# A change to a kernel

A Trainium2 kernel in raw Bass. Each change is traced through the code before it is run; then its result is given, and at the end why.

## The inputs

From the reference program:

~~~python
kernel_name = 'mk_macaron_d2_jaxref_r8_a1fea6'
~~~

The reference program's inputs, by name, type and shape:

~~~text
L0_attn_x: float32 [2, 1024, 128]
L0_attn_Wq: float32 [128, 128]
L0_attn_bq: float32 [128]
L0_attn_Wk: float32 [128, 128]
L0_attn_bk: float32 [128]
L0_attn_Wv: float32 [128, 1024]
L0_attn_bv: float32 [1024]
L0_attn_gamma: float32 [128]
L0_attn_beta: float32 [128]
L0_ffn_W_r: float32 [128, 128]
L0_ffn_W_k: float32 [128, 128]
L0_ffn_W_v: float32 [128, 128]
L0_ffn_mu_r: float32 [128]
L0_ffn_mu_k: float32 [128]
L1_attn_Wq: float32 [128, 128]
L1_attn_Wk: float32 [128, 128]
L1_attn_Wv: float32 [128, 128]
L1_attn_Wbeta: float32 [8, 128]
L1_attn_bbeta: float32 [8]
L1_attn_Walpha: float32 [8, 128]
L1_attn_balpha: float32 [8]
L1_attn_Wo: float32 [128, 128]
L1_attn_bo: float32 [128]
L1_ffn_Wr: float32 [128, 16]
L1_ffn_br: float32 [16]
L1_ffn_W1: float32 [16, 128, 128]
L1_ffn_b1: float32 [16, 128]
L1_ffn_g1: float32 [16, 128]
L1_ffn_be1: float32 [16, 128]
L1_ffn_W2: float32 [16, 128, 128]
L1_ffn_b2: float32 [16, 128]
~~~

## The kernel

This version passes the check below. Parts that the changes do not touch are left out, as marked.

~~~python
from contextlib import ExitStack
import concourse.bass as bass
from concourse import mybir
F32 = mybir.dt.float32
BF16 = mybir.dt.bfloat16
I32 = mybir.dt.int32
ACT = mybir.ActivationFunctionType
ALU = mybir.AluOpType
AX = mybir.AxisListType
P = 128
B, S = 2, 1024
NT = B * S // P
TB = NT // B
NH, DK = 8, 16
NE = 16
# ... lines 16 to 18 left out
CLOCK_FILL = 28
PAD = 8
# ... lines 21 to 30 left out
for _name, _n in (("ident", P), ("causal", P), ("blocks", P), ("rank", NE), ("quarter", 4), ("ones", P), ("head", NH), ("tiles", 32), ("tile", 1), ("pick", 8)):
# ... lines 32 to 40 left out
def build(nc, A):
    with ExitStack() as ctx:
        def sb(name, shape, dt=F32):
            return ctx.enter_context(nc.sbuf_tensor(name, shape, dt))
        def sem(name):
            return ctx.enter_context(nc.semaphore(name))
        x = sb("x", [P, NT, P])
        xl = sb("xl", [P, NT, P])
        xt = sb("xt", [P, B, PAD + S])
# ... lines 50 to 55 left out
        bvs = sb("bvs", [P, P])
# ... lines 57 to 75 left out
        ps = ctx.enter_context(nc.psum_tensor("ps", [P, 8, 512], F32))
        scratch = nc.dram_tensor("att_parts", [B, 2, NH, 3, DK, S], BF16, kind="Internal").ap()
# ... lines 78 to 82 left out
        def wc(name):
            a, n = WCOLS[name]
            return w[:, a:a + n]
        def cc(name):
            a, n = CCOLS[name]
            return cst[:, a:a + n]
# ... lines 89 to 91 left out
        def arena_f(at, *shape):
            n = 1
            for d in shape:
                n *= d
            v = arena[:, at:at + n]
            names = "abcd"[:len(shape)]
            if len(shape) == 1:
                return v
            return v.rearrange("p (" + " ".join(names) + ") -> p " + " ".join(names),
                               **{k: d for k, d in zip(names, shape)})
        def route_f(at, *shape):
            n = 1
            for d in shape:
                n *= d
            v = route[:, at:at + n]
            names = "abcd"[:len(shape)]
            if len(shape) == 1:
                return v
            return v.rearrange("p (" + " ".join(names) + ") -> p " + " ".join(names),
                               **{k: d for k, d in zip(names, shape)})
# ... lines 112 to 119 left out
        s_x = [sem(f"x_loaded{half}") for half in range(B)]
# ... lines 121 to 125 left out
        s_set = sem("constants_set")
# ... lines 127 to 131 left out
        s_wvs = sem("summed_wv_ready")
        class Steps:
            def __init__(self, eng, s):
                self.eng, self.s, self.n = eng, s, 0
# ... lines 136 to 141 left out
            def advance(self, chain):
                if chain.last:
                    self.eng.wait_ge(self.s, chain.last)
                chain.last = next(chain.steps, None)
                return chain.last is None
            def finish(self, chain):
                while not self.advance(chain):
                    pass
# ... lines 150 to 154 left out
        class Chain:
            def __init__(self, steps):
                self.steps, self.last = steps, 0
        def keep_clock(pe, bank, n):
            for _ in range(n):
                pe.matmul(ps[:, bank, :], zerob[:, 0:P], zerob[:, :], start=True, stop=True)
        def bc(ap, shape):
            return ap.to_broadcast(shape)
        class Norm:
            stat = sem("norm_stats")
# ... lines 165 to 172 stand in the diff
        nmr = small[:, 1, 0:NT]
        mean = small[:, 2, 0:NT]
        def rsqrt(vs, out, v, n, at=12, ti=0):
            y, t, hv = small[:, at, 0:n], small[:, at + 1, 0:n], small[:, at + 2, 0:n]
# ... lines 177 to 184 left out
        def norm_vector_stats(dve, vs, n, half, double, apply=True):
# ... lines 186 to 214 left out
        def norm_scalar_apply(act, n, half):
            act.wait_ge(n.stat, n.stats[half] + 1)
            for t in range(TB * half + 1, TB * (half + 1), 2):
                ins = nc.scalar.activation(xl[:, t, :], x[:, t, :], ACT.Identity, bias=nmr[:, t:t + 1],
                                           scale=rstd[:, t:t + 1])
            ins.then_inc(n.xl_a, 1)
        def norm_tensor(pe, n, half):
            pe.wait_ge(n.xl_v, n.applied[half] + 1)
            pe.wait_ge(n.xl_a, n.applied[half] + 1)
            for g in range(2):
# ... lines 225 to 231 stand in the diff
                ready(g)
                if i:
                    pe.wait_ge(Raw.xt, 2 * i)
                for j in range(4):
                    ins = pe.transpose(ps[:, 6 + g, j * P:(j + 1) * P], x[:, TB * b + 4 * g + j, :], cc("ident"))
                ins.then_inc(Raw.tp, 1)
        def raw_scalar(act, i, b):
            for g in range(2):
                act.wait_ge(Raw.tp, 2 * i + g + 1)
                nc.scalar.activation(xt[:, b, PAD + 512 * g:PAD + 512 * (g + 1)], ps[:, 6 + g, :], ACT.Copy).then_inc(Raw.xt, 1)
        def xt_out(half, g, permuted):
            if permuted:
# ... lines 244 to 272 stand in the diff
            k, r, v = sem("f_k"), sem("f_r"), sem("f_v")
            relu, ka, rs = sem("f_relu"), sem("f_relu_squared"), sem("f_gate")
            done, added = sem("f_gated"), sem("f_x_added")
            def __init__(self, before, places, k_banks, r_banks, v_banks):
                self.before = before
                self.banks = {"k": k_banks, "r": r_banks, "v": v_banks}
                self.xd, self.xr, self.xk = ([arena_f(places[b][i], S) for b in range(B)] for i in range(3))
                self.relu_, self.ka_, self.gate_, self.t_ = (
                    [arena_f(places[q // 2][i] + 512 * (q % 2), 512) for q in range(2 * B)] for i in range(3, 7))
            def bank(self, name, q):
                return ps[:, self.banks[name][q % 2], :]
        def ffn_vector_mix(dve, vs, n, f, half):
            dve.wait_ge(n.xt_a, n.turned[half] + 1)
            dve.wait_ge(n.xt_v, n.turned[half] + 1)
            cur, prev = xt[:, half, PAD:PAD + S], xt[:, half, PAD - 1:PAD - 1 + S]
            vs.step(nc.vector.tensor_tensor(f.xd[half], cur, prev, ALU.subtract))
            nc.vector.scalar_tensor_tensor(out=f.xk[half], in0=f.xd[half], scalar=wc("mu_k"), in1=prev,
                                           op0=ALU.mult, op1=ALU.add).then_inc(f.mixed, 1)
            nc.vector.scalar_tensor_tensor(out=f.xr[half], in0=f.xd[half], scalar=wc("mu_r"), in1=prev,
                                           op0=ALU.mult, op1=ALU.add).then_inc(f.mixed, 1)
        def ffn_tensor_k(pe, f, half):
            for q in (2 * half, 2 * half + 1):
                pe.wait_ge(f.mixed, f.before + 2 * half + 1)
                if half:
                    pe.wait_ge(f.relu, f.before + q - 1)
                at = 512 * (q % 2)
                pe.matmul(f.bank("k", q), wc("ffn_k"), f.xk[half][:, at:at + 512], start=True, stop=True).then_inc(f.k, 1)
        def ffn_tensor_r(pe, f, half):
            for q in (2 * half, 2 * half + 1):
                pe.wait_ge(f.mixed, f.before + 2 * half + 2)
                if f.banks["r"] == f.banks["k"]:
                    pe.wait_ge(f.relu, f.before + q + 1)
                elif half:
                    pe.wait_ge(f.rs, f.before + q - 1)
                for j in range(4):
                    at = 512 * (q % 2) + j * P
                    ins = pe.matmul(f.bank("r", q)[:, j * P:(j + 1) * P], f.xr[half][:, at:at + P], wc("ffn_r"),
                                    start=True, stop=True)
                ins.then_inc(f.r, 1)
        def ffn_tensor_v(pe, f, half):
            for q in (2 * half, 2 * half + 1):
                pe.wait_ge(f.ka, f.before + q + 1)
                if f.banks["v"] == f.banks["r"]:
                    pe.wait_ge(f.rs, f.before + q + 1)
                elif half:
                    pe.wait_ge(f.done, f.before + q - 1)
                for j in range(4):
                    ins = pe.matmul(f.bank("v", q)[:, j * P:(j + 1) * P], f.ka_[q][:, j * P:(j + 1) * P], wc("ffn_v"),
                                    start=True, stop=True)
                ins.then_inc(f.v, 1)
# ... lines 323 to 344 left out
        NQ = 4
        a_qs = arena_b(0, B, NH, S)
        a_ks = arena_b(8192, B, NH, S)
# ... lines 348 to 355 stand in the diff
        a_nmr = arena_f(30784, NQ, 4)
        a_nmj = arena_f(30800, NQ, 4)
        a_nmb = arena_b(30816, 2, 48)
        a_nmt = arena_b(30864, 2, P)
        a_rd = arena_f(30992, 4, 4)
        class a:
            raw, f32 = sem("a_qk_product"), sem("a_qk_float")
            p1, r1, p2, p3 = sem("a_part1"), sem("a_rest1"), sem("a_part2"), sem("a_part3")
            vps, v = sem("a_values_product"), sem("a_values")
            stored = [sem(f"a_parts_stored{i}") for i in range(2 * B)]
# ... lines 366 to 371 stand in the diff
            ot_a, ot_v = sem("a_out_by_scalar"), sem("a_out_by_vector")
            otp, done = sem("a_out_turned"), sem("a_out_normalised")
        HEADS = [(b, h) for b in range(B) for h in range(NH)]
        NO = 2 * len(HEADS) // NQ
# ... lines 376 to 381 stand in the diff
        for o in range(NO):
            for k in range(32):
# ... lines 384 to 389 left out
        RING_FIRST = turn_at[0] + 4
# ... lines 391 to 393 left out
        def ring_upto(n):
            return min(len(ring), RING_FIRST + (n * (len(ring) - RING_FIRST) + RING_OVER - 1) // RING_OVER)
        def score_bank(n):
            return n % 3 if n < FREE_FROM else (n - FREE_FROM) % 4
# ... lines 398 to 476 stand in the diff
                sp.wait_ge(a.mpu, turn_at[o] + 1)
# ... lines 478 to 495 stand in the diff
                        pe.matmul(ps[:, bank, :], a_qs[0:96, b, h, j * P:(j + 1) * P],
                                  a_ks[0:96, b, h, keys * 512:(keys + 1) * 512], start=True, stop=True).then_inc(a.mp, 1)
                    else:
                        pe.wait_ge(a.nm, o + 1)
                        pe.wait_ge(a.mpu, u - 2)
                        pe.transpose(ps[0:48, bank, 0:64].bitcast(BF16), a_nmb[:, o % 2, :], identb[:, :])\
                            .then_inc(a.mp, 1)
                    done.ring += 1
            def scores(n):
                o, i, h4 = n // 32, n % 32 // 4, n % 4
                b, h0, half = octet(o)
                if n % 32 == 0:
                    pe.wait_ge(a.nmrow[o % 2], 16 * NQ * (o // 2 + 1))
# ... lines 509 to 512 left out
                pe.matmul(ps[:, score_bank(n), :], a_ks[0:99, b, h0 + h4, i * P:(i + 1) * P],
                          a_qs[0:99, b, h0 + h4, half * 512:(half + 1) * 512], start=True, stop=True).then_inc(a.st, 1)
# ... lines 515 to 524 left out
            def turn_out(o):
                pe.wait_ge(a.ot_v if o % 2 else a.ot_a, o // 2 + 1)
                at = 512 * (o % 2)
# ... lines 528 to 537 stand in the diff
                for h4 in range(4):
                    scores(4 * step + h4)
                    ring_units(ring_upto(4 * step + h4 + 1))
# ... lines 541 to 547 left out
        def att_vector(dve, vs, between, in_last_octet):
# ... lines 549 to 555 left out
            def ring_units(upto):
                while done.ring < upto:
# ... lines 558 to 570 left out
                    else:
                        if o >= 2:
                            dve.wait_ge(a.nmrow[o % 2], 16 * NQ * (o // 2))
# ... lines 574 to 583 left out
            def out_add(o):
# ... lines 585 to 588 left out
                nc.vector.tensor_tensor(
                    a_tmp[:, half, :, :].rearrange("p h (j g) -> p j h g", j=4), v[:, :, :, 0:DK],
                    bc(a_rd[:, :, :].unsqueeze(3), [P, 4, NQ, DK]), ALU.mult).then_inc(a.done, 1)
# ... lines 592 to 606 left out
        def att_scalar(act, between):
            for i in range(2 * B):
                act.wait_ge(a.stored[i], 48)
            for n in range(NSC):
                o, step = n // 32, n // 4
                between(act, n)
                if n % 64 == 38:
# ... lines 614 to 616 left out
                    nc.scalar.activation(a_ot[:, 0:512], ps[:, 4, :], ACT.Copy).then_inc(a.ot_a, 1)
# ... lines 618 to 622 left out
        def att_pool_negmax(pool, gs):
            for o in range(NO):
# ... lines 625 to 627 left out
                nm, r1 = a_nmj[:, :, :], a_nmr[:, :, :]
                parts = a_nmb[:, o % 2, :].rearrange("p (h i j) -> p i h j", h=NQ, i=3)
# ... lines 630 to 681 left out
        class Moe:
# ... lines 683 to 685 left out
            turned, pick = sem("e_bases_turned"), sem("e_tile_one_hot")
# ... lines 687 to 691 left out
            def __init__(self, i, b, n, banks):
                self.i, self.b, self.n = i, b, n
                self.logit_bank, self.count_bank = banks
                self.sent, self.bias, self.brow = self.rows_sent[b], self.got[b], self.rows_got[b]
                self.turn = i // B + 1
                self.all_sent = 16 * 2 * TB * (i // B + 1)
        class t:
            xg = [sem(f"t_rows_loaded{g}") for g in range(NGR)]
            xt, xtc = sem("t_rows_turned"), sem("t_rows_in")
# ... lines 701 to 864 left out
        def moe_tensor(pe, pair, between):
# ... lines 866 to 876 left out
            def hidden(u):
# ... lines 878 to 884 left out
                at = [pe.snap(r, min_val=0, max_val=(NE - 1) * P) for r in regs]
# ... lines 886 to 901 left out
            def out(u):
# ... lines 903 to 907 left out
                regs, at = where.pop(u)
# ... lines 909 to 933 left out
        def moe_scalar(act, pair, between):
# ... lines 935 to 949 left out
            def gelu(u):
# ... lines 951 to 954 left out
                for j in range(tiles_in(g)):
                    k = 4 * g + j
                    ins = nc.scalar.activation(t_a[:, u % 2, j * P:(j + 1) * P], ps[:, TURN_BANK, j * P:(j + 1) * P], ACT.Gelu,
                                               bias=r_sel[m.b][:, 1, k:k + 1], scale=r_sel[m.b][:, 0, k:k + 1])
# ... lines 959 to 971 left out
            def store(u):
# ... lines 973 to 1026 left out
        NG = 2 * NH
# ... lines 1028 to 1047 left out
        FRONT_BANKS = [(4, 5, 6, 7), (6, 7)]
        class l:
            tables = sem("l_rope_tables")
            sums, centred, swapped = sem("l_weight_sums"), sem("l_weights_centred"), sem("l_weights_swapped")
            tp, xt = sem("l_x_turned"), sem("l_x_in")
# ... lines 1053 to 1058 left out
            vps, vp = sem("l_v_products"), sem("l_values_spread")
# ... lines 1060 to 1064 left out
        def front_bank(b, kind, i):
            banks = FRONT_BANKS[b]
# ... lines 1067 to 1075 left out
        def lin_weight(name):
            a0 = WCOLS["lin_qkvab"][0]
            at, n = {"q": (0, P), "k": (P, P), "v": (2 * P, P), "ab": (3 * P, NG)}[name]
            return w[:, a0 + at:a0 + at + n]
        def lin_tensor_sums(pe):
            a0, r0 = WCOLS["lin_qkvab"][0], WCOLS["router"][0]
            pe.matmul(ps[:, 0, 0:3 * P + NG], cc("ones"), w[:, a0:a0 + 3 * P + NG], start=True, stop=True)
            pe.matmul(ps[:, 0, 400:400 + NE], cc("ones"), w[:, r0:r0 + NE], start=True, stop=True).then_inc(l.sums, 1)
        def lin_vector_centre(dve):
            dve.wait_ge(l.sums, 1)
            for at, n, a0 in ((0, 3 * P + NG, WCOLS["lin_qkvab"][0]), (400, NE, WCOLS["router"][0])):
                nc.vector.scalar_tensor_tensor(out=w[:, a0:a0 + n], in0=ps[:, 0, at:at + n], scalar=-1.0 / P, in1=w[:, a0:a0 + n],
                                               op0=ALU.mult, op1=ALU.add).then_inc(l.centred, 1)
# ... lines 1089 to 1096 left out
        class LinTensor:
            def __init__(self, pe, b, m):
                self.pe, self.b, self.m = pe, b, m
# ... lines 1100 to 1113 left out
            def ab(self):
                bank = self.bank("ab", 0)
                self.pe.wait_ge(l.xt, 2 * self.b + 2)
# ... lines 1117 to 1127 left out
            def cum(self):
# ... lines 1129 to 1132 left out
                self.pe.matmul(ps[:, bank, 64:128], cc("ones"), ln, start=True, stop=True).then_inc(l.cum, 1)
            def q(self, i):
                bank = self.bank("q", i)
                g = i // 2
                self.pe.matmul(ps[:, bank, :], l_wp[0][:, :] if i % 2 else lin_weight("q"),
                               xt[:, self.b, PAD + 512 * g:PAD + 512 * (g + 1)], start=True, stop=True).then_inc(l.qp, 1)
# ... lines 1139 to 1144 left out
            def v(self, g):
# ... lines 1146 to 1149 left out
                ins.then_inc(l.vps, 1)
# ... lines 1151 to 1164 left out
            def scores(self, t):
                T = TB * self.b + t
# ... lines 1167 to 1176 left out
            def values(self, t):
                T = TB * self.b + t
                g, at = T // 4, (t % 4) * P
# ... lines 1180 to 1185 left out
                for par in range(2):
                    for i in range(4):
                        ins = self.pe.matmul(ps[32 * i:32 * i + 32, 4 + g % 2, at:at + P], l_vp[:, T, 2 * i + par, :],
                                             l_as[T % 2][:, 2 * i + par, :], start=False, stop=(par == 1))
                ins.then_inc(l.o, 1)
# ... lines 1191 to 1197 stand in the diff
                                         start=False, stop=(j == 3))
                ins.then_inc(l.done, 1)
# ... lines 1200 to 1264 left out
        class LinScalar:
            def __init__(self, act, b):
                self.act, self.b = act, b
            def x_in(self, g):
                self.act.wait_ge(l.tp, 2 * self.b + g + 1)
                nc.scalar.activation(xt[:, self.b, PAD + 512 * g:PAD + 512 * (g + 1)], ps[:, front_bank(self.b, "turn", g), :],
                                     ACT.Copy).then_inc(l.xt, 1)
# ... lines 1272 to 1283 left out
            def decay_spread(self):
                self.act.wait_ge(l.dqs, self.b + 1)
                nc.scalar.activation(l_ot[self.b].rearrange("p t (h d) -> p t h d", h=NH),
                                     bc(l_dq[self.b].unsqueeze(3), [P, TB, NH, DK]), ACT.Copy).then_inc(l.dqr, 1)
            def q_in(self, g):
                self.act.wait_ge(l.qd, 2 * self.b + g + 1)
                for i in range(4):
                    nc.scalar.activation(l_qm[self.b][:, i, 512 * g:512 * (g + 1)], l_qt[self.b][:, 512 * g:512 * (g + 1)], ACT.Copy,
                                         scale=cc("quarter")[:, i:i + 1]).then_inc(l.qm, 1)
# ... lines 1293 to 1314 left out
        class LinVector:
            def __init__(self, dve, vs, b):
                self.dve, self.vs, self.b = dve, vs, b
                self.ts = slice(TB * b, TB * (b + 1))
# ... lines 1319 to 1363 left out
            def v(self, g):
# ... lines 1365 to 1370 left out
                dst = l_vp[:, ts, :, :].rearrange("p t (i two) d -> p t i two d", two=2)
# ... lines 1372 to 1375 left out
            def states(self):
# ... lines 1377 to 1387 left out
                for t in range(TB - 1):
                    T = TB * b + t
# ... lines 1390 to 1394 left out
            def mask(self, t):
                T = TB * self.b + t
# ... lines 1397 to 1399 left out
                nc.vector.tensor_tensor(
                    l_as[T % 2], ps[:, 2 * (t % 2):2 * (t % 2) + 2, :].rearrange("p k (m t) -> p (k m) t", m=4),
                    bc(cc("causal").unsqueeze(1), [P, NH, P]), ALU.mult).then_inc(l.as_, 1)
# ... lines 1403 to 1413 left out
        def lin_vector(dve, vs, m, n, after, m5):
# ... lines 1415 to 1430 left out
            norms = Chain(norm_vector_stats(dve, vs, n, 1, False, False))
# ... lines 1432 to 1460 left out
            norms = Chain(norm_vector_stats(dve, vs, after, 0, False))
# ... lines 1462 to 1481 left out
            l1.add(1)
            dve.wait_ge(l.y, 4)
# ... lines 1484 to 1490 stand in the diff
        n5 = Norm((10, 11), (8, 9))
        m3 = [Moe(b, b, n3, ((0, 1), (6, 7))[b]) for b in range(B)]
# ... lines 1493 to 1495 left out
        def _(sp):
            for g in range(4):
                sp.dma_start(x[:, 4 * g:4 * g + 4, :],
                             A["x"].rearrange("(t p) d -> p t d", p=P)[:, 4 * g:4 * g + 4, :]).then_inc(s_x[g // 2], 16)
# ... lines 1500 to 1502 left out
            sp.dma_start(arena_f(28672, NH * P), A["wv"]).then_inc(s_wv, 16)
            sp.dma_start(w1[:, :, :], A["w1"].rearrange("e c f -> c e f")).then_inc(s_mix, 16)
            sp.dma_start(w2[:, :, :], A["w2"].rearrange("e c f -> c e f")).then_inc(s_mix, 16)
            sp.dma_start(b1[:, :], A["b1"]).then_inc(s_mix, 16)
# ... lines 1507 to 1518 stand in the diff
                sp.dma_start(rows_in[b].rearrange("(p j) c -> p (j c)", p=P)[:, 0:15 * 256].rearrange("p (a b) -> p a b", b=256),
                             bc(zerof[:, :].unsqueeze(1), [P, 15, 256])).then_inc(s_clean, 16)
# ... lines 1521 to 1525 left out
            for i, parts in enumerate((b1p, b2p)):
                sp.dma_start(bias_parts[:, i], parts[:, :, :]).then_inc(s_b1row, 16)
            sp.wait_ge(n2.stat, n2.stats[1] + 1)
            for k in range(2):
                sp.dma_start(l_rope[:, k, :], A["consts"][:, CTOTAL + 2 * S * k:CTOTAL + 2 * S * (k + 1)]).then_inc(l.tables, 16)
# ... lines 1531 to 1537 left out
        def out_bias_parts(steps):
            bo, rest = rc("bo")[0:96], route_f(0, P)[0:96]
            parts = [arena_b(31360 + P // 2 * i, P)[0:96] for i in range(3)]
# ... lines 1541 to 1545 left out
            steps.step(nc.gpsimd.tensor_copy(bo3[0:1], parts[0][0:1]))
            steps.step(nc.gpsimd.tensor_copy(bo3[32:33], parts[1][32:33]))
            nc.gpsimd.tensor_copy(bo3[64:65], parts[2][64:65]).then_inc(s_set, 1)
        @block.gpsimd
        def _(pool):
# ... lines 1551 to 1556 stand in the diff
            nc.gpsimd.tensor_copy(onesb[:, :], cc("ones")).then_inc(s_set, 1)
# ... lines 1558 to 1568 stand in the diff
            nc.gpsimd.memset(l_vp[:, :, :, :], 0.0).then_inc(l.vp, 1)
            moe_pool_fetch(pool, m3[0])
            moe_pool_fetch(pool, m3[1])
            moe_pool_send(pool, m5[0])
# ... lines 1573 to 1578 stand in the diff
                norm_tensor(pe, n2, 0)
            if step == 56:
                ffn_tensor_k(pe, f2, 0)
            if step == 58:
                ffn_tensor_r(pe, f2, 0)
            if step == 60:
                ffn_tensor_v(pe, f2, 0)
        def scalar_in_attention(act, p):
# ... lines 1587 to 1594 left out
            if p == NSC:
                norm_scalar_apply(act, n3, 0)
        def vector_between(vs):
# ... lines 1598 to 1603 stand in the diff
                    vs.finish(stats)
            return between
        def vector_in_last_octet(dve, vs, add):
            norm_vector_xt(dve, n2, 0)
            ffn_vector_mix(dve, vs, n2, f2, 0)
# ... lines 1609 to 1612 left out
        def centre_experts(dve, vs):
# ... lines 1614 to 1624 left out
            nc.vector.tensor_tensor(b1p[:, 2, :], b1r[:, :], b1p[:, 1, :], ALU.subtract).then_inc(s_b1, 1)
            vs.step(nc.vector.tensor_copy(b2p[:, 0, :], b2[:, :]))
            vs.step(nc.vector.tensor_tensor(b2r[:, :], b2[:, :], b2p[:, 0, :], ALU.subtract))
            vs.step(nc.vector.tensor_copy(b2p[:, 1, :], b2r[:, :]))
            nc.vector.tensor_tensor(b2p[:, 2, :], b2r[:, :], b2p[:, 1, :], ALU.subtract).then_inc(s_b1, 1)
# ... lines 1630 to 1643 stand in the diff
                .then_inc(s_wvs, 1)
            ffn_vector_add(dve, vs, f0, 0)
            vs.finish(Chain(norm_vector_stats(dve, vs, n1, 0, True)))
            ffn_vector_add(dve, vs, f0, 1)
# ... lines 1648 to 1658 stand in the diff
            for _ in range(10):
                vs.advance(norms)
            vs.finish_both(norms, Chain(moe_vector_gap(dve, vs, m3[0])))
            ffn_vector_mix(dve, vs, n2, f2, 1)
            vs.finish(Chain(moe_vector_slots(dve, vs, m3[0])))
# ... lines 1664 to 1675 left out
            vs.finish(Chain(moe_vector_slots(dve, vs, m5[1])))
# ... lines 1677 to 1679 left out
            moe_vector_tiles(dve, vs, m5, behind_m5)
# ... lines 1681 to 1700 stand in the diff
            norm_scalar_xt_both(act, n2, 1)
# ... lines 1702 to 1719 left out
        def _(pe):
            pe.wait_ge(s_set, 2)
# ... lines 1722 to 1734 stand in the diff
            ins.then_inc(s_get, 1)
# ... lines 1736 to 1747 stand in the diff
            keep_clock(pe, FILL_BANK, 6)
            norm_tensor(pe, n2, 1)
            moe_tensor_count(pe, m3[0])
            keep_clock(pe, FILL_BANK, 10)
            ffn_tensor_k(pe, f2, 1)
# ... lines 1753 to 1802 left out
    half = DK // 2
# ... lines 1804 to 1842 left out
~~~

## The check

Each version is built for the chip and then run in the instruction-level simulator with its race detector on. The run must end, and the outputs must be finite and agree with the reference within bounds. A version can fail by a data race, a semaphore race, a deadlock, NaN or inf, wrong values, a read of memory that it has not written, or a refusal by the build. The simulator fills memory that was never written with NaN and refuses most reads of bytes that still belong to an earlier tile. The race detector takes semaphore waits and drains, with what follows from them, as order. Queue order serves between TensorE's matmuls and transposes, except in the row-tile case below; on another engine it does not order a compute instruction's write after an earlier compute instruction's read, whatever the distance. It also counts as data races, when nothing orders them, two engines on one PSUM bank and 32-partition quadrant, reads included; two matmuls from different row tiles of one tiling mode into one bank and quadrant; and two Pool instructions in which different Q7 cores both read or both write the same 16 partitions, the cores being counted from each operand's start partition. A wait on an engine's compute instruction covers its earlier compute instructions. Most reads of SBUF or PSUM bytes last written under another tensor's name are refused, padding included.

## Change 1, to the kernel above

~~~diff
--- before.py
+++ after.py
@@ -165,8 +165,8 @@
             xl_v, xl_a = sem("norm_xl_by_vector"), sem("norm_xl_by_scalar")
             tp = sem("norm_turned")
             xt_v, xt_a = sem("norm_xt_by_vector"), sem("norm_xt_by_scalar")
-            def __init__(self, stats, applied=(0, 0), turned=(0, 0)):
-                self.stats, self.applied, self.turned = stats, applied, turned
+            def __init__(self, stats, applied=(0, 0), turned=(0, 0), banks=((6, 7), (6, 7))):
+                self.stats, self.applied, self.turned, self.banks = stats, applied, turned, banks
         class Raw:
             tp, xt = sem("raw_turned"), sem("raw_in")
         rstd = small[:, 0, 0:NT]
@@ -225,7 +225,7 @@
                 if n.turned[half]:
                     pe.wait_ge(n.xt_a if g == 0 else n.xt_v, n.turned[half])
                 for j in range(4):
-                    ins = pe.transpose(ps[:, 6 + g, j * P:(j + 1) * P], xl[:, TB * half + 4 * g + j, :], cc("ident"))
+                    ins = pe.transpose(ps[:, n.banks[half][g], j * P:(j + 1) * P], xl[:, TB * half + 4 * g + j, :], cc("ident"))
                 ins.then_inc(n.tp, 1)
         def raw_tensor(pe, i, b, ready):
             for g in range(2):
@@ -244,29 +244,28 @@
                 v = xt[:, half, PAD:PAD + S].rearrange("c (j r) -> c j r", j=8)[:, :, 64 * g:64 * g + 64]
                 return v
             return xt[:, half, PAD + 512 * g:PAD + 512 * (g + 1)]
-        def norm_xt_in(g, permuted):
-            if permuted:
-                return ps[:, 6 + g, :].rearrange("c (r j) -> c j r", j=8)
-            return ps[:, 6 + g, :]
+        def norm_xt_in(n, half, g, permuted):
+            turned = ps[:, n.banks[half][g], :]
+            return turned.rearrange("c (r j) -> c j r", j=8) if permuted else turned
         def norm_scalar_xt(act, n, half, permuted=False, affine=False):
             act.wait_ge(n.tp, 2 * n.turned[half] + 1)
             if affine:
-                ins = nc.scalar.activation(xt_out(half, 0, permuted), norm_xt_in(0, permuted), ACT.Identity,
+                ins = nc.scalar.activation(xt_out(half, 0, permuted), norm_xt_in(n, half, 0, permuted), ACT.Identity,
                                            bias=wc("beta"), scale=wc("gamma"))
             else:
-                ins = nc.scalar.activation(xt_out(half, 0, permuted), norm_xt_in(0, permuted), ACT.Copy)
+                ins = nc.scalar.activation(xt_out(half, 0, permuted), norm_xt_in(n, half, 0, permuted), ACT.Copy)
             ins.then_inc(n.xt_a, 1)
         def norm_scalar_xt_both(act, n, half):
             norm_scalar_xt(act, n, half)
             act.wait_ge(n.tp, 2 * n.turned[half] + 2)
-            nc.scalar.activation(xt_out(half, 1, False), norm_xt_in(1, False), ACT.Copy).then_inc(n.xt_v, 1)
+            nc.scalar.activation(xt_out(half, 1, False), norm_xt_in(n, half, 1, False), ACT.Copy).then_inc(n.xt_v, 1)
         def norm_vector_xt(dve, n, half, permuted=False, affine=False):
             dve.wait_ge(n.tp, 2 * n.turned[half] + 2)
             if affine:
-                ins = nc.vector.tensor_scalar(xt_out(half, 1, permuted), norm_xt_in(1, permuted), wc("gamma"),
+                ins = nc.vector.tensor_scalar(xt_out(half, 1, permuted), norm_xt_in(n, half, 1, permuted), wc("gamma"),
                                               wc("beta"), ALU.mult, ALU.add)
             else:
-                ins = nc.vector.tensor_copy(xt_out(half, 1, permuted), norm_xt_in(1, permuted))
+                ins = nc.vector.tensor_copy(xt_out(half, 1, permuted), norm_xt_in(n, half, 1, permuted))
             ins.then_inc(n.xt_v, 1)
         class Ffn:
             mixed = sem("f_mixed")
@@ -348,8 +347,9 @@
         a_v = arena_f(16384, NT, NH, 32)
         a_p = arena_f(20480, 16, 512)
         a_parts = arena_b(20480, B, 6, S)
-        a_f = arena_f(20480 + 6144, S)
-        a_r = arena_f(20480 + 7168, S)
+        a_f = [arena_f(26624 + 2048 * i, S) for i in range(2)]
+        a_r = [arena_f(27648 + 2048 * i, S) for i in range(2)]
+        a_sel = route_f(384, 2 * P).bitcast(BF16)[:, 0:4 * 64].rearrange("p (h c) -> p h c", h=4)
         a_ot = arena_f(28672, S)
         a_tmp = arena_f(29696, 2, 4, P // 2)
         a_nm = arena_f(30720, 2, 2, 16)
@@ -366,6 +366,7 @@
             stack = [sem(f"a_stack{i}") for i in range(4)]
             onesv = sem("a_ones_set")
             mp, mpu = sem("a_ring_filled"), sem("a_ring_taken")
+            sp, sel = sem("a_rows_selected"), sem("a_rows_in")
             mn, nm = sem("a_negmax"), sem("a_negmax_parts")
             nmrow = [sem(f"a_negmax_rows{i}") for i in range(2)]
             st, ex, av = sem("a_scores"), sem("a_probs"), sem("a_values_summed")
@@ -376,6 +377,7 @@
         def octet(o):
             b, h0 = HEADS[NQ * (o // 2)]
             return b, h0, o % 2
+        STACKED = {1: 4 + 1, 2: 8, 4: 8 + 1, 6: 8}
         RING_BANKS = (3, 6, 7)
         TURN_AFTER = 5
         ring = []
@@ -398,79 +400,101 @@
         def att_tensor_project(pe, n, half):
             pe.wait_ge(n.xt_a, n.turned[half] + 1)
             pe.wait_ge(n.xt_v, n.turned[half] + 1)
-            if half == 0:
-                pe.wait_ge(s_wvs, 2)
-            for i, name in enumerate(("att_q", "att_k")):
-                if half:
-                    pe.wait_ge(a.f32, i + 1)
-                for g in range(2):
-                    ins = pe.matmul(ps[:, 2 * i + g, :], wc(name), xt[:, half, PAD + 512 * g:PAD + 512 * (g + 1)],
-                                    start=True, stop=True)
-                ins.then_inc(a.raw, 1)
+            for i in range(2):
+                att_tensor_qk(pe, half, i)
+            att_tensor_v(pe, half)
+        def att_tensor_qk(pe, half, i):
             if half:
-                pe.wait_ge(a.v, 1)
+                pe.wait_ge(n1.xt_a, n1.turned[1] + 1)
+                pe.wait_ge(n1.xt_v, n1.turned[1] + 1)
+                pe.wait_ge(a.f32, 2 + i)
+            for g in range(2):
+                ins = pe.matmul(ps[:, (0 if half else 2 * i) + g, :], wc(("att_q", "att_k")[i]),
+                                xt[:, half, PAD + 512 * g:PAD + 512 * (g + 1)], start=True, stop=True)
+            ins.then_inc(a.raw, 1)
+        def att_tensor_v(pe, half):
+            pe.wait_ge(s_wvs, 2)
+            if half:
+                pe.wait_ge(a.sel, NSEL)
             for t in range(TB):
                 ins = pe.matmul(ps[:, 4 + t // 4, (t % 4) * P:(t % 4 + 1) * P],
                                 xt[:, half, PAD + t * P:PAD + (t + 1) * P], wvs[:, :], start=True, stop=True)
             ins.then_inc(a.vps, 1)
-        def att_scalar_project(act, half, between=None):
-            for i in range(2):
-                u = 2 * half + i
-                if i and between:
-                    between()
-                act.wait_ge(a.raw, u + 1)
-                if u:
-                    act.wait_ge(a.r1, u)
-                nc.scalar.activation(a_f[:, :].rearrange("p (a b) -> p a b", a=2), ps[:, 2 * i:2 * i + 2, :],
-                                     ACT.Identity, bias=wc("bq" if i == 0 else "bk")).then_inc(a.f32, 1)
-                act.wait_ge(a.f32, u + 1)
-                nc.scalar.activation(a_parts[:, half, 3 * i, :], a_f[:, :], ACT.Copy).then_inc(a.p1, 1)
-                act.wait_ge(a.r1, u + 1)
-                nc.scalar.activation(a_parts[:, half, 3 * i + 1, :], a_r[:, :], ACT.Copy).then_inc(a.p2, 1)
-        def att_vector_project(dve, half, between=None):
-            for i in range(2):
-                u = 2 * half + i
-                if i and between:
-                    between()
-                dve.wait_ge(a.p1, u + 1)
-                if u:
-                    dve.wait_ge(a.p3, u)
-                nc.vector.tensor_tensor(a_r[:, :], a_f[:, :], a_parts[:, half, 3 * i, :], ALU.subtract).then_inc(a.r1, 1)
-                if i == 0:
-                    dve.wait_ge(a.vps, half + 1)
-                    nc.vector.tensor_tensor(
-                        a_v[:, TB * half:TB * (half + 1), :, 0:DK],
-                        ps[:, 4:6, :].rearrange("p a (b c d) -> p (a b) c d", b=4, c=NH),
-                        bc(bvs[:, :].rearrange("p (c d) -> p c d", c=NH).unsqueeze(1), [P, TB, NH, DK]),
-                        ALU.add).then_inc(a.v, 1)
-                dve.wait_ge(a.r1, u + 1)
-                dve.wait_ge(a.p2, u + 1)
-                nc.vector.tensor_tensor(a_parts[:, half, 3 * i + 2, :], a_r[:, :], a_parts[:, half, 3 * i + 1, :],
-                                        ALU.subtract).then_inc(a.p3, 1)
-        def att_sync_stack(sp, b, store, quads):
-            def to_dram(i):
-                for k, made in enumerate((a.p1, a.p2, a.p3)):
-                    sp.wait_ge(made, 2 * b + i + 1)
-                    sp.dma_start(scratch[b, i, :, k], a_parts[:, b, 3 * i + k, :]).then_inc(a.stored[2 * b + i], 16)
-            def back(i, quad):
-                hs = slice(NQ * quad, NQ * quad + NQ)
-                sp.wait_ge(a.stored[2 * b + i], 48)
-                dst, runs = ((a_qs, ((0, 1), (0, 1), (0, 1), (1, 1), (1, 1), (2, 1))), (a_ks, ((0, 3), (0, 2), (0, 1))))[i]
-                at = 0
-                for part, n in runs:
-                    sp.dma_start(dst[at:at + DK * n, b, hs, :],
-                                 scratch[b, i, hs, part:part + n].rearrange("h k d s -> (k d) h s"))\
-                        .then_inc(a.stack[2 * b + quad], 16)
-                    at += DK * n
-            if store:
-                to_dram(0)
-                if quads:
-                    back(0, quads[0])
-                to_dram(1)
-            for quad in quads:
-                if not store or quad != quads[0]:
-                    back(0, quad)
-                back(1, quad)
+        Q_PARTS, K_PARTS = (0, 0, 1, 2, 0, 1), (1, 2, 0, 0, 0, 1)
+        NSEL = 3 * NQ
+        def select_of(i):
+            h, what = i // 3, i % 3
+            if what == 0:
+                return h, 0, Q_PARTS, 0, a_qs[0:96, 0, h, 0:512]
+            return h, 3, K_PARTS, 512 * (what - 1), a_ks[0:96, 0, h, 512 * (what - 1):512 * what]
+        def att_tensor_select(pe, i):
+            h, first, parts, at, _ = select_of(i)
+            if i == 0:
+                pe.wait_ge(s_set, 9)
+            if i < 2:
+                pe.wait_ge(a.v, 1)
+                pe.wait_ge(a.p3, i + 1)
+            else:
+                pe.wait_ge(a.sel, i - 1)
+            for c in range(3):
+                one, two = parts[2 * c], parts[2 * c + 1]
+                out = ps[32 * c:32 * c + 32, 4 + i % 2, :]
+                if one == two:
+                    ins = pe.matmul(out, a_sel[:, h, 16:48], a_parts[:, 0, first + one, at:at + 512], start=True, stop=True)
+                else:
+                    pe.matmul(out, a_sel[:, h, 32:64], a_parts[:, 0, first + one, at:at + 512], start=True, stop=False)
+                    ins = pe.matmul(out, a_sel[:, h, 0:32], a_parts[:, 0, first + two, at:at + 512], start=False, stop=True)
+            ins.then_inc(a.sp, 1)
+        def att_scalar_select(act, i):
+            act.wait_ge(a.sp, i + 1)
+            nc.scalar.activation(select_of(i)[4], ps[0:96, 4 + i % 2, :], ACT.Copy).then_inc(a.sel, 1)
+        def att_scalar_f32(act, half, i):
+            u = 2 * half + i
+            act.wait_ge(a.raw, u + 1)
+            if half:
+                act.wait_ge(a.r1, u - 1)
+            bank = 0 if half else 2 * i
+            nc.scalar.activation(a_f[i].rearrange("p (a b) -> p a b", a=2), ps[:, bank:bank + 2, :],
+                                 ACT.Identity, bias=wc("bq" if i == 0 else "bk")).then_inc(a.f32, 1)
+            act.wait_ge(a.f32, u + 1)
+            nc.scalar.activation(a_parts[:, half, 3 * i, :], a_f[i], ACT.Copy).then_inc(a.p1, 1)
+        def att_scalar_part2(act, half, i):
+            u = 2 * half + i
+            act.wait_ge(a.r1, u + 1)
+            nc.scalar.activation(a_parts[:, half, 3 * i + 1, :], a_r[i], ACT.Copy).then_inc(a.p2, 1)
+        def att_vector_rest(dve, half, i):
+            u = 2 * half + i
+            dve.wait_ge(a.p1, u + 1)
+            if half:
+                dve.wait_ge(a.p3, u - 1)
+            nc.vector.tensor_tensor(a_r[i], a_f[i], a_parts[:, half, 3 * i, :], ALU.subtract).then_inc(a.r1, 1)
+        def att_vector_part3(dve, half, i):
+            u = 2 * half + i
+            dve.wait_ge(a.r1, u + 1)
+            dve.wait_ge(a.p2, u + 1)
+            nc.vector.tensor_tensor(a_parts[:, half, 3 * i + 2, :], a_r[i], a_parts[:, half, 3 * i + 1, :],
+                                    ALU.subtract).then_inc(a.p3, 1)
+        def att_vector_values(dve, half):
+            dve.wait_ge(a.vps, half + 1)
+            nc.vector.tensor_tensor(
+                a_v[:, TB * half:TB * (half + 1), :, 0:DK],
+                ps[:, 4:6, :].rearrange("p a (b c d) -> p (a b) c d", b=4, c=NH),
+                bc(bvs[:, :].rearrange("p (c d) -> p c d", c=NH).unsqueeze(1), [P, TB, NH, DK]),
+                ALU.add).then_inc(a.v, 1)
+        def att_sync_store(sp, b, i):
+            for k, made in enumerate((a.p1, a.p2, a.p3)):
+                sp.wait_ge(made, 2 * b + i + 1)
+                sp.dma_start(scratch[b, i, :, k], a_parts[:, b, 3 * i + k, :]).then_inc(a.stored[2 * b + i], 16)
+        def att_sync_back(sp, b, i, quad, first=0):
+            hs = slice(NQ * quad, NQ * quad + NQ)
+            sp.wait_ge(a.stored[2 * b + i], 48)
+            dst, runs = ((a_qs, ((0, 1), (0, 1), (1, 2), (0, 2))), (a_ks, ((1, 2), (0, 1), (0, 1), (0, 2))))[i]
+            at = 0
+            for part, n in runs:
+                sp.dma_start(dst[at:at + DK * n, b, hs, first:],
+                             scratch[b, i, hs, part:part + n].rearrange("h k d s -> (k d) h s")[:, :, first:])\
+                    .then_inc(a.stack[2 * b + quad], 16)
+                at += DK * n
         def att_sync_negmax_rows(sp, first, last):
             for o in range(first, last):
                 b, h0, half = octet(o)
@@ -478,18 +502,23 @@
                 for k in range(NQ):
                     sp.dma_start(a_qs[96:99, b, h0 + k, 512 * half:512 * (half + 1)].rearrange("i (j s) -> i j s", j=4),
                                  a_nmt[12 * k:12 * k + 12, o % 2, :]).then_inc(a.nmrow[o % 2], 16)
-        def att_tensor(pe, between):
+        def att_tensor(pe, between, ahead):
             class done:
                 ring = 0
             def ring_units(upto):
                 while done.ring < upto:
                     u = done.ring
+                    ahead(pe, u)
                     kind, o, k = ring[u]
                     b, h0, half = octet(o)
                     bank = RING_BANKS[u % 3]
                     if kind == "mp":
-                        if k == 0 and o % 2 == 0:
-                            pe.wait_ge(a.stack[o // 2], 16 * (9 if o % 4 else 10))
+                        if o == 0 and k % 8 == 0:
+                            pe.wait_ge(a.sel, 3 * (k // 8 + 1))
+                        if o == 0 and k == 0:
+                            pe.wait_ge(a.f32, 2)
+                        if k == 0 and o in STACKED:
+                            pe.wait_ge(a.stack[o // 2], 16 * STACKED[o])
                         if u >= 3:
                             pe.wait_ge(a.mpu, u - 2)
                         h, j, keys = h0 + k // 8, 4 * half + k % 8 // 2, k % 2
@@ -528,10 +557,8 @@
                 for j in range(4):
                     ins = pe.transpose(ps[:, 4 + o % 2, j * P:(j + 1) * P], a_ot[:, at + j * P:at + (j + 1) * P], cc("ident"))
                 ins.then_inc(a.otp, 1)
+            ring_units(RING_FIRST)
             pe.wait_ge(a.v, 2)
-            pe.wait_ge(a.f32, 4)
-            lin_tensor_sums(pe)
-            ring_units(RING_FIRST)
             pe.wait_ge(l.centred, 2)
             for step in range(NSC // 4):
                 o, i = step // 8, step % 8
@@ -1191,7 +1218,7 @@
             def project(self, half):
                 g = 2 * self.b + half
                 self.pe.wait_ge(l.oc, g + 1)
-                self.pe.wait_ge(s_set, 9)
+                self.pe.wait_ge(s_set, 10)
                 self.pe.matmul(ps[:, 4 + g % 2, :], onesb[0:96, :], bc(bo3[:, :].unsqueeze(1), [96, 4, P]), start=True, stop=False)
                 for j in range(4):
                     ins = self.pe.matmul(ps[:, 4 + g % 2, j * P:(j + 1) * P], l_ot[self.b][:, 4 * half + j, :], wc("lin_o"),
@@ -1484,7 +1511,7 @@
         def places(*starts):
             return [start + S * i for start, n in starts for i in range(n)]
         n0, f0 = Norm((0, 1), (0, 1), (0, 1)), Ffn(0, [places((20480, 7)), places((4096, 4), (12288, 3))], (0, 1), (2, 3), (4, 5))
-        n1 = Norm((2, 3), (2, 3), (2, 3))
+        n1 = Norm((2, 3), (2, 3), (2, 3), ((6, 7), (0, 1)))
         n2, f2 = Norm((4, 6), (4, 6), (4, 5)), Ffn(2 * B, [places((0, 4), (8192, 3)), places((20480, 7))], (6, 7), (6, 7), (6, 7))
         n3 = Norm((5, 7), (5, 7))
         n4 = Norm((8, 9))
@@ -1507,12 +1534,19 @@
             sp.dma_start(b2[:, :], A["b2"]).then_inc(s_mix, 16)
             sp.wait_ge(s_set, 5)
             att_sync_ones(sp, 0)
-            att_sync_stack(sp, 0, True, (0, 1))
-            att_sync_stack(sp, 1, True, ())
+            for i in range(2):
+                att_sync_store(sp, 0, i)
+            att_sync_back(sp, 0, 0, 0, 512)
+            for i in range(2):
+                att_sync_back(sp, 0, i, 1)
             sp.wait_ge(n1.stat, n1.stats[1] + 1)
             att_sync_ones(sp, 1)
+            for i in range(2):
+                att_sync_store(sp, 1, i)
             att_sync_negmax_rows(sp, 0, 1)
-            att_sync_stack(sp, 1, False, (0, 1))
+            for quad in range(2):
+                for i in range(2):
+                    att_sync_back(sp, 1, i, quad)
             att_sync_negmax_rows(sp, 1, 2)
             sp.wait_ge(s_set, 2)
             for b in range(B):
@@ -1551,6 +1585,7 @@
             nc.gpsimd.memset(xt[:, :, 0:PAD], 0.0).then_inc(s_set, 1)
             nc.gpsimd.memset(zerob[:, :], 0.0).then_inc(s_set, 1)
             att_pool_set(pool)
+            nc.gpsimd.memset(a_sel[:, :, :], 0.0).then_inc(a.onesv, 1)
             pool.wait_ge(s_w, 48)
             nc.gpsimd.tensor_copy(pick[:, :, :], bc(cc("pick")[0:24].unsqueeze(2), [24, 8, P])).then_inc(s_set, 1)
             nc.gpsimd.tensor_copy(identb[:, :], cc("ident")).then_inc(s_set, 1)
@@ -1558,11 +1593,15 @@
             nc.gpsimd.tensor_scalar(laterb[:, :], cc("causal"), -1.0, None, ALU.add).then_inc(s_set, 1)
             nc.gpsimd.memset(r_run[:, 0:8], 0.0).then_inc(s_set, 1)
             nc.gpsimd.memset(r_base[:, 0:1], 0.0).then_inc(s_set, 1)
-            pool.wait_ge(s_set, 8)
+            pool.wait_ge(a.onesv, 3)
+            nc.gpsimd.tensor_copy(a_sel[:, :, 16:48].rearrange("p h (r d) -> p h r d", r=2),
+                                  bc(cc("ident")[:, 0:4 * DK].rearrange("p (h d) -> p h d", h=4).unsqueeze(2), [P, 4, 2, DK]))\
+                .then_inc(s_set, 1)
+            pool.wait_ge(s_set, 9)
             lin_pool_swap(pool)
             steps = Steps(pool, s_p)
             out_bias_parts(steps)
-            pool.wait_ge(s_set, 9)
+            pool.wait_ge(s_set, 10)
             att_pool_negmax(pool, steps)
             moe_pool_send(pool, m3[0])
             moe_pool_send(pool, m3[1])
@@ -1573,6 +1612,19 @@
             moe_pool_send(pool, m5[1])
             moe_pool_fetch(pool, m5[0])
             moe_pool_fetch(pool, m5[1])
+        def tensor_in_first_octet(pe, u):
+            if u < 24 and u % 2 and u % 8 < 7:
+                att_tensor_select(pe, 3 * (u // 8 + 1) + u % 8 // 2)
+            if u == 4:
+                pe.wait_ge(a.f32, 1)
+                norm_tensor(pe, n1, 1)
+            if u in (10, 12):
+                att_tensor_qk(pe, 1, (u - 10) // 2)
+            if u == 26:
+                att_tensor_v(pe, 1)
+            if u == 28:
+                pe.wait_ge(a.f32, 4)
+                lin_tensor_sums(pe)
         def tensor_in_attention(pe, step):
             if step == 53:
                 pe.wait_ge(a.mpu, len(ring))
@@ -1598,6 +1650,16 @@
             stats = Chain(norm_vector_stats(nc.vector, vs, n2, 0, False))
             first = ring_upto(32 * 4 + 12)
             def between(dve, u):
+                if u == 6:
+                    norm_vector_xt(dve, n1, 1, permuted=True, affine=True)
+                if u in (14, 18):
+                    att_vector_rest(dve, 1, (u - 14) // 4)
+                if u in (22, 26):
+                    att_vector_part3(dve, 1, (u - 22) // 4)
+                if u == 28:
+                    att_vector_values(dve, 1)
+                if u == 31:
+                    lin_vector_centre(dve)
                 if first <= u:
                     vs.advance(stats)
                 if u == len(ring) - 1:
@@ -1630,14 +1692,21 @@
         @block.vector
         def _(dve):
             vs = Steps(dve, s_v)
-            for half in range(2):
-                dve.wait_ge(s_x[half], 32)
-                vs.finish(Chain(norm_vector_stats(dve, vs, n0, half, False)))
+            dve.wait_ge(s_x[0], 32)
+            vs.finish(Chain(norm_vector_stats(dve, vs, n0, 0, False)))
+            dve.wait_ge(s_x[1], 32)
+            norms = Chain(norm_vector_stats(dve, vs, n0, 1, False))
+            for _ in range(8):
+                vs.advance(norms)
             dve.wait_ge(s_set, 4)
             dve.wait_ge(s_w, 48)
-            for half in range(2):
-                norm_vector_xt(dve, n0, half)
-                ffn_vector_mix(dve, vs, n0, f0, half)
+            norm_vector_xt(dve, n0, 0)
+            for _ in range(4):
+                vs.advance(norms)
+            ffn_vector_mix(dve, vs, n0, f0, 0)
+            vs.finish(norms)
+            norm_vector_xt(dve, n0, 1)
+            ffn_vector_mix(dve, vs, n0, f0, 1)
             dve.wait_ge(s_wv, 16)
             nc.vector.tensor_reduce(wvs[:, :], arena_f(28672, P, 8), AX.X, ALU.add).then_inc(s_wvs, 1)
             nc.vector.tensor_reduce(bvs[:, :], rc("bv").rearrange("p (a b) -> p a b", b=8), AX.X, ALU.add)\
@@ -1648,11 +1717,20 @@
             dve.wait_ge(s_get, 1)
             nc.vector.tensor_copy(ge[:, :, :], ps[0:NE, 1, 0:2 * P].rearrange("p (a b) -> p a b", a=2)).then_inc(s_ge, 1)
             norm_vector_xt(dve, n1, 0, permuted=True, affine=True)
-            vs.finish(Chain(norm_vector_stats(dve, vs, n1, 1, True)))
+            norms = Chain(norm_vector_stats(dve, vs, n1, 1, True))
+            for _ in range(10):
+                vs.advance(norms)
+            att_vector_rest(dve, 0, 0)
+            for _ in range(5):
+                vs.advance(norms)
+            att_vector_rest(dve, 0, 1)
+            att_vector_part3(dve, 0, 0)
+            for _ in range(3):
+                vs.advance(norms)
+            att_vector_part3(dve, 0, 1)
             dve.wait_ge(s_wvs, 2)
-            att_vector_project(dve, 0, lambda: norm_vector_xt(dve, n1, 1, permuted=True, affine=True))
-            att_vector_project(dve, 1)
-            lin_vector_centre(dve)
+            att_vector_values(dve, 0)
+            vs.finish(norms)
             att_vector(dve, vs, vector_between(vs), vector_in_last_octet)
             dve.wait_ge(s_set, 8)
             norms = Chain(norm_vector_stats(dve, vs, n2, 1, False))
@@ -1681,20 +1759,33 @@
             moe_vector_add(dve, vs, m5[1])
         @block.scalar
         def _(act):
-            for half in range(2):
-                norm_scalar_apply(act, n0, half)
+            norm_scalar_apply(act, n0, 0)
             act.wait_ge(s_w, 48)
-            for half in range(2):
-                norm_scalar_xt(act, n0, half)
+            norm_scalar_xt(act, n0, 0)
+            norm_scalar_apply(act, n0, 1)
             ffn_scalar_k(act, f0, 0)
+            norm_scalar_xt(act, n0, 1)
             ffn_scalar_r(act, f0, 0)
             ffn_scalar_k(act, f0, 1)
             ffn_scalar_r(act, f0, 1)
             norm_scalar_apply(act, n1, 0)
             norm_scalar_xt(act, n1, 0, permuted=True, affine=True)
+            for i in range(2):
+                att_scalar_f32(act, 0, i)
+            for i in range(2):
+                att_scalar_part2(act, 0, i)
+            for i in range(3):
+                att_scalar_select(act, i)
             norm_scalar_apply(act, n1, 1)
-            att_scalar_project(act, 0, lambda: norm_scalar_xt(act, n1, 1, permuted=True, affine=True))
-            att_scalar_project(act, 1)
+            for i in range(3, 6):
+                att_scalar_select(act, i)
+            norm_scalar_xt(act, n1, 1, permuted=True, affine=True)
+            for i in range(6, NSEL):
+                att_scalar_select(act, i)
+            for i in range(2):
+                att_scalar_f32(act, 1, i)
+            for i in range(2):
+                att_scalar_part2(act, 1, i)
             att_scalar(act, scalar_in_attention)
             raw_scalar(act, 0, 0)
             norm_scalar_apply(act, n2, 1)
@@ -1722,13 +1813,16 @@
             keep_clock(pe, 0, CLOCK_FILL)
             pe.wait_ge(s_w, 48)
             pe.wait_ge(s_set, 4)
-            for half in range(2):
-                norm_tensor(pe, n0, half)
-            for half in range(2):
-                ffn_tensor_k(pe, f0, half)
-                ffn_tensor_r(pe, f0, half)
-                ffn_tensor_v(pe, f0, half)
-            keep_clock(pe, 0, CLOCK_FILL)
+            norm_tensor(pe, n0, 0)
+            keep_clock(pe, 0, 6)
+            ffn_tensor_k(pe, f0, 0)
+            ffn_tensor_r(pe, f0, 0)
+            norm_tensor(pe, n0, 1)
+            ffn_tensor_v(pe, f0, 0)
+            ffn_tensor_k(pe, f0, 1)
+            ffn_tensor_r(pe, f0, 1)
+            ffn_tensor_v(pe, f0, 1)
+            keep_clock(pe, 0, 8)
             pe.wait_ge(f0.relu, 4)
             for i, name in enumerate(("g1", "be1")):
                 ins = pe.transpose(ps[0:NE, 1, i * P:(i + 1) * P], wc(name), cc("ident"))
@@ -1736,12 +1830,10 @@
             norm_tensor(pe, n1, 0)
             pe.wait_ge(s_ge, 1)
             att_tensor_project(pe, n1, 0)
-            norm_tensor(pe, n1, 1)
-            pe.wait_ge(a.f32, 1)
-            keep_clock(pe, 0, CLOCK_FILL)
-            att_tensor_project(pe, n1, 1)
+            for i in range(3):
+                att_tensor_select(pe, i)
             pe.wait_ge(a.onesv, 2)
-            att_tensor(pe, tensor_in_attention)
+            att_tensor(pe, tensor_in_attention, tensor_in_first_octet)
             raw_tensor(pe, 0, 0, lambda g: pe.wait_ge(f2.added, 2 * B + g + 1))
             pe.wait_ge(a.done, NO)
             moe_tensor_logits(pe, m3[0])
~~~

### Trace

1. The diff, hunk by hunk.
   - `Norm` gains `banks`. `norm_tensor`, `norm_xt_in`, `norm_scalar_xt` and `norm_vector_xt` index PSUM by it.
   - `a_f` and `a_r` become pairs in the arena; `a_sel` is placed in `route`.
   - New semaphores `a.sp`, `a.sel`; new `STACKED` counts.
   - Projection is split into `att_tensor_qk`, `att_tensor_v`, scalar and vector pieces. `att_tensor_select` and `att_scalar_select` build quad 0 rows through PSUM banks 4 and 5.
   - `att_tensor` takes `ahead`; its waits on `a.stack` change, and `lin_tensor_sums` moves.
   - `s_set` threshold 9 becomes 10 in `project`.
   - `n1` gets banks (6,7) and (0,1).
   - The sync engine's stores and loads are reordered; Pool adds a memset and a copy of `a_sel`.
   - `tensor_in_first_octet` and additions to `between` run half 1 work inside the first octet.
   - The vector, scalar and tensor bodies are interleaved anew.

2. Does the selection build the right rows? `a_sel` holds identity columns for head h at 16:32 and 32:48, and zeros at 0:16 and 48:64. Slice 16:48 copies one part into both 16-row halves, 32:64 fills the first half, 0:32 the second. With `Q_PARTS` (0,0,1,2,0,1) and `K_PARTS` (1,2,0,0,0,1) the pairs are q0k1, q0k2, q1k0, q2k0, q0k0, q1k1. The DMA runs `((0,1),(0,1),(1,2),(0,2))` and `((1,2),(0,1),(0,1),(0,2))` expand to the same lists. The order agrees.

3. Do the two matmuls into one quadrant lose a sum? Each c has its own 32-partition quadrant, and the pair is `start=True` then `start=False`. The Trainium skill's PSUM page says `first_mm` clears bits over bank × written quadrants only, so the other two quadrants keep theirs. All use K=128, so no second row tile appears. Operands are BF16 in SBUF, output fp32. This is legal.

4. Is `a_sel` written before it is read? Memset increments `a.onesv`; Pool waits `a.onesv` 3 before the copy, so cores cannot cross. Counting `s_set`: xt 1, zerob 2, pick 3, identb 4, onesb 5, laterb 6, r_run 7, r_base 8, `a_sel` 9, bo3 10. Select 0 waits 9, `project` waits 10. That count fits. Other users of `route` columns 384 to 511 are left out.

5. Does `a_f[1]` (28672 to 29696) overwrite `wv` too early? `s_wvs` is now waited only in `att_tensor_v`, after the q and k products. ACT, however, follows n1 half 0, whose statistics DVE issues after both reductions; a wait on that later DVE work covers them. Closed.

6. Reuse of `a_f` and `a_r` at half 1: `att_scalar_f32(act, 1, i)` waits `a.r1` ≥ u-1 (1, then 2), and each `rest` waited `a.p1`, so ACT's own earlier read is covered. `att_vector_rest` waits `a.p3` ≥ 1, then 2, and part3 waited `a.p2`. Both closed.

7. Stack counts: o=1 needs 5×16 on `stack[0]`. The old 10 against 9 gives one ones transfer per b; four loads plus one make 5. Others: 8, 9, 8 from 4+4 (+1). Agreement. Octet 0 no longer waits for the ones rows itself, but RING_FIRST exceeds 32 if octet 1 units precede the turn, which lies in lines left out.

8. Now the tensor queue inside the first octet. `ahead(pe, u)` runs before unit u. The line `if u < 24 and u % 2 and u % 8 < 7` calls `att_tensor_select(pe, 3 * (u // 8 + 1) + u % 8 // 2)`. By hand: u=1 gives 3, u=3 gives 4, u=5 gives 5, u=9 gives 6, u=11 gives 7, u=13 gives 8, u=17 gives 9, u=19 gives 10, u=21 gives 11. Selects 0 to 2 come before the octet.

9. First trips. Select 0 waits `a.v` 1 and `a.p3` 1; DVE reaches `att_vector_values` after part3(0,1), and PE has issued `att_tensor_v` by then. Unit 0 waits `a.sel` 3, supplied by ACT's `for i in range(3)`. At u=4 `norm_tensor(pe, n1, 1)` needs `n.xl_a`, which ACT gives right after select 2, and banks 0 and 1, whose q read is covered by `a.f32` 1 and ge read by `s_ge`. These proceed.

10. Middle trip. Unit 8 waits `a.sel` 6: selects 3 to 5 were issued at u=1, 3, 5. At u=10 `att_tensor_qk(pe, 1, 0)` waits `n1.xt_a` 4 and `n1.xt_v` 4; ACT's `norm_scalar_xt` follows select 5 and DVE's follows at its u=6. It also waits `a.f32` 2, already met. The product goes to banks 0 and 1 and `a.raw` becomes 3.

11. At u=11 select 7 is issued, so `a.sp` reaches 8. At u=12, `if u in (10, 12)` calls `att_tensor_qk(pe, 1, 1)`. Its line `pe.wait_ge(a.f32, 2 + i)` asks for 3, because bank pair 0,1 is reused. Who gives the third increment? `att_scalar_f32(act, 0, 0)` and `(0, 1)` give 1 and 2; only `att_scalar_f32(act, 1, 0)` gives 3.

12. Where does ACT issue it? After `norm_scalar_xt(act, n1, 1, ...)` ACT runs `for i in range(6, NSEL): att_scalar_select(act, i)` with NSEL = 12, and only then `att_scalar_f32(act, 1, i)`. Select 8 on ACT waits `a.sp` ≥ 9. PE issues select 8 at u=13, behind the blocked wait at u=12.

13. Could anything else move either side? `a.sp` is incremented only in `att_tensor_select`, once per call; `a.f32` only in `att_scalar_f32`. DVE touches neither. The Trainium skill's PSUM page describes ScalarE's queue as strict FIFO; the waits stand in each engine's program order, so ACT cannot step past select 8 and PE cannot step past u=12. The cycle is PE (needs `a.f32` 3) → ACT (needs `a.sp` 9) → PE.

14. Remaining places: `att_tensor_v(pe, 1)` at u=26 waits `a.sel` 12 and `lin_tensor_sums` at u=28 waits `a.f32` 4; neither is reached. Up to u=12 no unordered access was found: ring bank 3 is covered by `a.f32` 2, banks 6 and 7 by the waits on xt.

15. Weighing: the circular wait of steps 11 to 13 holds on every schedule and uses printed lines only. The left-out `route` users are merely possible. The run is expected to stop in the first octet with PE and ACT waiting on each other.

Verdict before the run: it deadlocks (chance of passing: 3 in 100).

### Result

The version deadlocked.

~~~text
DeadlockException: Deadlock detected!
simulate(): machine quiescent with 50 timeline(s) still parked — deadlock:
  core 0 I-1130: parked on SemWait { wait: SyncWait { sync_type: semaphore, id: 149, ant_name: Some("a_ring_filled"), wait_mode: sem_ge_imm, wait_value: Some(13), wait_reg: None }, receive_overhead_ns: 7 }
  core 0 I-290: parked on SemWait { wait: SyncWait { sync_type: semaphore, id: 212, ant_name: Some("l_weights_centred"), wait_mode: sem_ge_imm, wait_value: Some(2), wait_reg: None }, receive_overhead_ns: 35 }
[cut]
~~~

## Trying a fix

Steps 11 to 13 found this cycle. The printed `a_ring_filled` wait for 13 is unit 12's, which PE never reaches; `l_weights_centred` 2 lies downstream. With PE's order kept, ACT must give `a.f32` 3 before select 8. Delaying PE alone would block DVE's `a.p1` wait at 14.

~~~diff
--- before.py
+++ after.py
@@ -1781,8 +1781,10 @@
                 att_scalar_select(act, i)
             norm_scalar_xt(act, n1, 1, permuted=True, affine=True)
-            for i in range(6, NSEL):
+            for i in range(6, 8):
                 att_scalar_select(act, i)
             for i in range(2):
                 att_scalar_f32(act, 1, i)
+            for i in range(8, NSEL):
+                att_scalar_select(act, i)
             for i in range(2):
                 att_scalar_part2(act, 1, i)
~~~

Selects 6 and 7 and the half 1 query product are issued before unit 12, so ACT can raise `a.f32` to 3; the key product then feeds 4. DVE's rests at 14 and 18 get `a.p1`, and selects 8 to 11 are in time for `a.sel` 9 and 12. Half 1 writes separate `a_parts`. Left-out uses of `route` and semaphore counts could still hide a fault, but the printed order favours a pass. Chance of passing: 80 in 100.

The patched version passed the check.

The run confirms that one ACT reordering ends the deadlock with PE's units unchanged; the patched version was not run on a chip. The patch cures the fault and keeps all of the change. It gives up a little: selects 8 to 11 on ACT now queue behind both half 1 float and first-part copies. The try ties `a_ring_filled` 13 to unit 12, but DVE's wait on it stands in left-out lines, so that reading is only likely.

## Why change 1 failed

The rule comes from the code: a wait holds back everything later on its engine, so its producer must not stand behind a wait that needs the blocked engine's later work. Before the change ACT had no selects: the old `att_scalar_project` waited on projection products, on DVE's `a.r1`, on its own `a.f32` and, through `between`, on the turned half 1 tiles; PE issued the products and the turned tiles without first waiting for something that ACT did later.

A chip would hang too: the Trainium skill's page on hangs names unsatisfiable waits as a cause, and its PSUM page gives ScalarE a strict FIFO.

The trace in hindsight. The trace's forecast was right. Steps 11 and 12 decided it, and step 13 closed the cycle by naming what increments `a.sp` and `a.f32`. One detail is false: step 5 says `s_wvs` is waited only in `att_tensor_v`, but DVE also has `dve.wait_ge(s_wvs, 2)`; its conclusion stands. Step 14 passes over a second cycle in the failing version: DVE's `att_vector_rest(dve, 1, 0)` at u=14 needs `a.p1` 3, which ACT gives only after select 11. PE issues that at u=21, after units whose `a.mpu` waits DVE can no longer meet. The first cycle masked it, and the patched version removes both, since ACT makes that part before select 8. Steps 4 and 7 rest partly on left-out lines (`route` users, RING_FIRST); the pass of the patched version, which leaves them standing, raises no objection.

To carry over. When work is interleaved into another engine's loop, list for each wait, one for the reuse of a PSUM bank included, the producer's place in its own engine's program order, and check that no earlier wait there needs, directly or through other engines, something the waiting engine issues later.
